# Second-layer row transpose: the DRAM round trip through `x1_cols` replaced by direct SBUF-to-SBUF DMAs, with the semaphore counts reworked

A Trainium2 kernel in raw Bass, reviewed for correctness before it was run.

## The reference

~~~python
import numpy as np
import jax
import jax.numpy as jnp
def _softmax(x, axis=-1):
    return jax.nn.softmax(x, axis=axis)
def _gelu(x):
    return jax.nn.gelu(x, approximate=True)
def _silu(x):
    return jax.nn.silu(x)
def _sigmoid(x):
    return jax.nn.sigmoid(x)
def _layernorm(x, axis=-1, eps=1e-05):
    m = jnp.mean(x, axis=axis, keepdims=True)
    v = jnp.var(x, axis=axis, keepdims=True)
    return (x - m) / jnp.sqrt(v + eps)
def _scatter_add(tgt, idx, src, axis=0):
    return tgt.at[idx].add(src)
def _segment_sum(src, seg, n):
    return jax.ops.segment_sum(src, seg, n)
kernel_name = 'mk_seq_preln_d1_jaxref_r2_2a0788'
def setup_inputs(seed: int=0):
    np.random.seed(seed)
    _w = jnp.asarray
    def _L0_attn_setup():
        import jax, jax.numpy as jnp
        import numpy as np
        B, N, D = (2, 4096, 512)
        H, Dh = (16, 64)
        P = H * Dh
        EPS = 1e-06
        DECAY_BIAS_SHIFT = 2.0
        def _elu_plus_one(x):
            return jax.nn.elu(x) + 1.0
        def _ssd_scan(q, k, v, a, eps):
            qT = jnp.moveaxis(q, 2, 0)
            kT = jnp.moveaxis(k, 2, 0)
            vT = jnp.moveaxis(v, 2, 0)
            aT = jnp.moveaxis(a, 2, 0)
            Bb, Hh, _, Dk = q.shape
            Dv = v.shape[-1]
            S0 = jnp.zeros((Bb, Hh, Dk, Dv), q.dtype)
            z0 = jnp.zeros((Bb, Hh, Dk), q.dtype)
            def step(carry, inp):
                S, z = carry
                qt, kt, vt, at = inp
                S = at[..., None, None] * S + kt[..., :, None] * vt[..., None, :]
                z = at[..., None] * z + kt
                num = jnp.einsum('bhk,bhkv->bhv', qt, S)
                den = jnp.einsum('bhk,bhk->bh', qt, z) + eps
                return ((S, z), num / den[..., None])
            _, outT = jax.lax.scan(step, (S0, z0), (qT, kT, vT, aT))
            return jnp.moveaxis(outT, 0, 2)
        key = jax.random.key(seed)
        ks = jax.random.split(key, 7)
        s_in = 1.0 / np.sqrt(D)
        s_out = 1.0 / np.sqrt(P)
        return {'x': jax.random.normal(ks[0], (B, N, D), jnp.float32), 'Wq': jax.random.normal(ks[1], (D, P), jnp.float32) * s_in, 'Wk': jax.random.normal(ks[2], (D, P), jnp.float32) * s_in, 'Wv': jax.random.normal(ks[3], (D, P), jnp.float32) * s_in, 'Wo': jax.random.normal(ks[4], (P, D), jnp.float32) * s_out, 'Wa': jax.random.normal(ks[5], (D, H), jnp.float32) * s_in, 'ba': jnp.zeros((H,), jnp.float32)}
    _L0_attn_in = _L0_attn_setup()
    def _L0_ffn_setup():
        import jax, jax.numpy as jnp
        import numpy as np
        B, S, K, N = (8, 4096, 512, 512)
        key = jax.random.key(seed)
        k1, k2, k3, k4 = jax.random.split(key, 4)
        x = jax.random.normal(k1, (B, S, K), dtype=jnp.float32)
        CB = jnp.clip(jnp.round(jax.random.normal(k2, (N, K), dtype=jnp.float32) * 42.0), -127.0, 127.0)
        SCB = jax.random.uniform(k3, (N,), dtype=jnp.float32, minval=0.5, maxval=2.0)
        bias = jax.random.normal(k4, (N,), dtype=jnp.float32) * 0.02
        return {'x': x, 'CB': CB, 'SCB': SCB, 'bias': bias}
    _L0_ffn_in = _L0_ffn_setup()
    _d = {'L0_attn_x': _L0_attn_in['x'], 'L0_attn_Wq': _L0_attn_in['Wq'], 'L0_attn_Wk': _L0_attn_in['Wk'], 'L0_attn_Wv': _L0_attn_in['Wv'], 'L0_attn_Wo': _L0_attn_in['Wo'], 'L0_attn_Wa': _L0_attn_in['Wa'], 'L0_attn_ba': _L0_attn_in['ba'], 'L0_ffn_CB': _L0_ffn_in['CB'], 'L0_ffn_SCB': _L0_ffn_in['SCB'], 'L0_ffn_bias': _L0_ffn_in['bias']}
    _x0 = _d['L0_attn_x']
    _d['L0_attn_x'] = jax.random.normal(jax.random.fold_in(jax.random.key(seed), 1), (4, 2048, 512), dtype=_x0.dtype)
    del _x0
    return _d
def reference(L0_attn_x, L0_attn_Wq, L0_attn_Wk, L0_attn_Wv, L0_attn_Wo, L0_attn_Wa, L0_attn_ba, L0_ffn_CB, L0_ffn_SCB, L0_ffn_bias):
    def _L0_attn_ref(x, Wq, Wk, Wv, Wo, Wa, ba):
        import jax, jax.numpy as jnp
        import numpy as np
        B, N, D = (2, 4096, 512)
        H, Dh = (16, 64)
        P = H * Dh
        EPS = 1e-06
        DECAY_BIAS_SHIFT = 2.0
        def _elu_plus_one(x):
            return jax.nn.elu(x) + 1.0
        def _ssd_scan(q, k, v, a, eps):
            qT = jnp.moveaxis(q, 2, 0)
            kT = jnp.moveaxis(k, 2, 0)
            vT = jnp.moveaxis(v, 2, 0)
            aT = jnp.moveaxis(a, 2, 0)
            Bb, Hh, _, Dk = q.shape
            Dv = v.shape[-1]
            S0 = jnp.zeros((Bb, Hh, Dk, Dv), q.dtype)
            z0 = jnp.zeros((Bb, Hh, Dk), q.dtype)
            def step(carry, inp):
                S, z = carry
                qt, kt, vt, at = inp
                S = at[..., None, None] * S + kt[..., :, None] * vt[..., None, :]
                z = at[..., None] * z + kt
                num = jnp.einsum('bhk,bhkv->bhv', qt, S)
                den = jnp.einsum('bhk,bhk->bh', qt, z) + eps
                return ((S, z), num / den[..., None])
            _, outT = jax.lax.scan(step, (S0, z0), (qT, kT, vT, aT))
            return jnp.moveaxis(outT, 0, 2)
        b, n, _ = x.shape
        q = (x @ Wq).reshape(b, n, H, Dh).transpose(0, 2, 1, 3)
        k = (x @ Wk).reshape(b, n, H, Dh).transpose(0, 2, 1, 3)
        v = (x @ Wv).reshape(b, n, H, Dh).transpose(0, 2, 1, 3)
        q = _elu_plus_one(q)
        k = _elu_plus_one(k)
        a = jax.nn.sigmoid(x @ Wa + ba + DECAY_BIAS_SHIFT)
        a = a.transpose(0, 2, 1)
        out = _ssd_scan(q, k, v, a, EPS)
        out = out.transpose(0, 2, 1, 3).reshape(b, n, P)
        return out @ Wo
    def _L0_ffn_ref(x, CB, SCB, bias):
        import jax, jax.numpy as jnp
        import numpy as np
        B, S, K, N = (8, 4096, 512, 512)
        out = jnp.einsum('bsk,nk->bsn', x, CB)
        out = out * (SCB * (1.0 / 127.0)) + bias
        return out
    x = L0_attn_x
    x = x + _L0_attn_ref(_layernorm(x, axis=-1), L0_attn_Wq, L0_attn_Wk, L0_attn_Wv, L0_attn_Wo, L0_attn_Wa, L0_attn_ba)
    x = x + _L0_ffn_ref(_layernorm(x, axis=-1), L0_ffn_CB, L0_ffn_SCB, L0_ffn_bias)
    return x
_drawn_inputs = setup_inputs
def setup_inputs(seed=0):
    import zlib
    import numpy as np
    out = dict(_drawn_inputs(seed))
    spreads = {'L0_attn_ba': (0.0, 0.522)}
    factors = {'L0_attn_Wq': 3.791, 'L0_ffn_bias': 30.734}
    for name, (base, spread) in spreads.items():
        noise = np.random.default_rng([zlib.crc32(name.encode()), seed]).standard_normal(out[name].shape)
        drawn = base * np.exp(spread * noise) if base else spread * noise
        out[name] = jnp.asarray(drawn.astype(out[name].dtype))
    for name, factor in factors.items():
        out[name] = (out[name] * factor).astype(out[name].dtype)
    return out
~~~

## The kernel before

This version passed the check below.

Parts that the change does not touch are left out, as marked.

~~~python
import concourse.bass as bass
from concourse import mybir
from contextlib import ExitStack
def gated_linear_attention_block(
    nc: bass.Bass,
    x: bass.AP,
    xT: bass.AP,
    Wq: bass.AP,
    Wk: bass.AP,
    Wv: bass.AP,
    Wo: bass.AP,
    Wa: bass.AP,
    ba: bass.AP,
    CBT: bass.AP,
    SCB: bass.AP,
    bias: bass.AP,
    out: bass.AP,
):
    fp32 = mybir.dt.float32
    fp32r = mybir.dt.float32r
    ALU = mybir.AluOpType
    ACT = mybir.ActivationFunctionType
    B, N, DM = x.shape
    P = Wq.shape[1]
    H = Wa.shape[1]
    DH = P // H
    E = DH + 1
    C = 128
    L = C // 2
    NC = B * N // C
    CB_ = N // C
    KT = DM // 128
    PT = P // 128
    U = 512
    NP = P // U
    NU = 3 * NP
    QT = U // (2 * C)
    NQ = PT // QT
    HU = U // DH
    GH = 4
    HH = 2 * GH
    GR = 32
    LN_EPS = 1e-5
    DEN_EPS = 1e-6
    SHIFT = 2.0
    FIRST, LAST = 4, NC - 4
    PE_FIRST, PE_LAST = 2, NC - 2
    x_rows = x.rearrange("b n d -> (b n) d")
    out_rows = out.rearrange("b n d -> (b n) d")
    xT_rows = xT.rearrange("q d c -> (q d) c")
    SQ = 32
    x1_cols = nc.dram_tensor("x1_cols", [NC, C * DM], fp32).ap()
    attn_cols = nc.dram_tensor("attn_cols", [NC, C * P], fp32).ap()
    decay_rows = nc.dram_tensor("decay_rows", [NC // 2, 4 * GR * L], fp32).ap()
    product_rows = nc.dram_tensor("product_rows", [NC, H * C], fp32).ap()
    norm_rows = nc.dram_tensor("norm_rows", [C, 4], fp32).ap()
    def slab(u):
        w = (Wq, Wk, Wv)[u * U // P]
        c = u * U % P
        return w[:, c:c + U].rearrange("(k p) n -> p k n", p=128)
    def row(eng, n):
        if isinstance(n, int):
            return n * C
        at = eng.snap(n * C)
        eng.compute_val(at)
        return at
    def exists(n):
        return not isinstance(n, int) or 0 <= n < NC
    def wait(eng, sem, value):
        if value is not None:
            eng.wait_ge(sem, value)
    def counts(eng, i, per, offsets):
        found = {}
        for d in offsets:
            if isinstance(i, int):
                found[d] = per * (i + d + 1) if i + d >= 0 else None
            else:
                found[d] = eng.snap(per * (i + d + 1))
                eng.compute_val(found[d])
        return found
    def steps(eng, step, first, last, looped=(FIRST, LAST)):
        for i in range(first, looped[0]):
            step(i, i // 2, i % 2)
        with eng.Fori(looped[0] // 2, looped[1] // 2) as r:
            for b in range(2):
                step(2 * r + b, r, b)
        for i in range(looped[1], last):
            step(i, i // 2, i % 2)
    with ExitStack() as ctx:
        def sb(name, shape, dt=fp32):
            return ctx.enter_context(nc.sbuf_tensor(name, shape, dt))
        def pb(name, banks=1):
            return ctx.enter_context(nc.psum_tensor(name, [128, 512 * banks], fp32))
        def sem(name):
            return ctx.enter_context(nc.semaphore(name))
        w_hi = sb("w_hi", [128, NU, KT, U], fp32r)
        w_lo = sb("w_lo", [128, NU, KT, U], fp32r)
        xT_hi = sb("xT_hi", [128, KT, 2 * C], fp32r)
        xT_lo = sb("xT_lo", [128, KT, 2 * C], fp32r)
        bias_b = sb("bias_b", [128, DM])
        at_rows = [sb(f"at_rows{b}", [128, P]) for b in range(2)]
        x_in = [sb(f"x_in{b}", [128, DM]) for b in range(2)]
        wa_raw = sb("wa_raw", [128, KT, H])
        wa = sb("wa", [128, KT, GR])
        xt = [sb(f"xt{b}", [128, DM]) for b in range(2)]
        xT_in = sb("xT_in", [128, KT, 2 * C])
        norm_b = bias_b[:, :].rearrange("p (c s a) -> p a s c", s=2, a=2)
# ... lines 108 to 133 left out
        D = sb("D", [128, H, L])
        M = sb("M", [128, 2, HH, L])
        S = [sb(f"S{b}", [128, PT, E]) for b in range(2)]
# ... lines 137 to 157 left out
        fT_hi, fT_lo = ([w[:, 3, 2 + b, :].rearrange("p (j c) -> p j c", c=C) for b in range(2)] for w in (w_hi, w_lo))
        fT_in = [t.rearrange("p (j c) -> p j c", c=C) for t in pieces(kT, 2)]
        x1t = pieces(D, 2)
        x1 = [t[:, :] for t in relu_t]
        x1b = [t[:, :] for t in exp_t]
# ... lines 163 to 172 left out
        G = [pb(f"G{b}") for b in range(2)]
        SC = pb("SC", 2)
        NUM = pb("NUM", 2)
        DS = pb("DS", 2)
        W = GH * E
        ZC = 512 - L
        TF = SC[:, :].rearrange("p (a x) -> p a x", a=2)[:, :, 0:KT * L]
        Y = [DS[:, 512:1024], DS[:, 0:512]]
        F = [NUM[:, 512:1024], NUM[:, 0:512]]
# ... lines 182 to 226 left out
        exp_q_ready = [sem(f"exp_q_ready{u}") for u in range(NQ)]
        k_ready = [sem(f"k_ready{j}") for j in range(NP)]
        q_ready = [sem(f"q_ready{u}") for u in range(NQ)]
        kT_ready = sem("kT_ready")
        kT_copied = [sem(f"kT_copied{a}") for a in range(2)]
        v_ready = [sem(f"v_ready{j}") for j in range(NP)]
        z_ready = sem("z_ready")
        logits_ready = sem("logits_ready")
        exp_z_ready = sem("exp_z_ready")
        one_exp_ready = sem("one_exp_ready")
        a_ready = sem("a_ready")
        pT_ready = sem("pT_ready")
        decay_ready = sem("decay_ready")
        decay_stored = sem("decay_stored")
        abc_loaded = [sem(f"abc_loaded{r}") for r in range(2)]
        pbc_loaded = [sem(f"pbc_loaded{r}") for r in range(2)]
        pc_ready = sem("pc_ready")
        D_ready = [sem(f"D_ready{r}") for r in range(2)]
        vw_ready = [sem(f"vw_ready{r}") for r in range(2)]
        qs_ready = [sem(f"qs_ready{r}") for r in range(2)]
        scores_ready = sem("scores_ready")
        M_ready = [sem(f"M_ready{r}") for r in range(2)]
        inter_ready = [sem(f"inter_ready{r}") for r in range(2)]
        num_ready = [sem(f"num_ready{r}") for r in range(2)]
        num_copied = [sem(f"num_copied{r}") for r in range(2)]
        delta_ready = [sem(f"delta_ready{r}") for r in range(2)]
        mid_ready = [sem(f"mid_ready{r}") for r in range(2)]
        carry_ready = [sem(f"carry_ready{r}") for r in range(2)]
        mid_scaled = [sem(f"mid_scaled{r}") for r in range(2)]
        state_ready = [sem(f"state_ready{r}") for r in range(2)]
        den_ready = [sem(f"den_ready{r}") for r in range(2)]
        rden_ready = [sem(f"rden_ready{r}") for r in range(2)]
        num_normal = [sem(f"num_normal{r}") for r in range(2)]
        attn_ready = [sem(f"attn_ready{r}") for r in range(2)]
        oT_hi_ready = [sem(f"oT_hi_ready{h}") for h in range(2)]
        oT_lo_ready = [sem(f"oT_lo_ready{h}") for h in range(2)]
        Y_ready = sem("Y_ready")
        x1_ready = sem("x1_ready")
        stats2_ready = sem("stats2_ready")
        moments2_ready = sem("moments2_ready")
        vareps2_ready = sem("vareps2_ready")
        rstd2_ready = sem("rstd2_ready")
        x1n_ready = sem("x1n_ready")
        x1b_ready = sem("x1b_ready")
        x1t_ready = sem("x1t_ready")
        x1t_stored = sem("x1t_stored")
        fT_loaded = sem("fT_loaded")
        fT_ready = sem("fT_ready")
        fT_hi_ready = sem("fT_hi_ready")
        fT_lo_ready = sem("fT_lo_ready")
        F_ready = sem("F_ready")
        y_ready = sem("y_ready")
        y_stored = sem("y_stored")
        block = ctx.enter_context(nc.Block())
        def xT_bank(s):
            return (SC, DS)[s][:, 0:512]
        def tokens(s):
            return slice(C * s, C * s + C)
        def tiles_of(bank):
            return bank.rearrange("p (k c) -> p k c", c=C)
        def stretch(a):
            return slice(L * a, L * a + L)
        def turned_in(b, r):
            return at_cols[b][:, r, :, :, :].rearrange("p a j t -> p j a t")
        def turned_out(t, r):
            return t[:, GH * r:GH * r + GH, :].rearrange("p j (a t) -> p j a t", a=2)
        def both_of(banks):
            return banks.rearrange("p a (j t) -> p a j t", t=L)
        def by_stretch(t):
            return t.rearrange("p j (a t) -> p a j t", a=2)
        def twos(r):
            return slice(GH * r, GH * (r + 1))
        def hs(r):
            return slice(HH * r, HH * (r + 1))
        def cols_of(n):
            return attn_cols[bass.ds(n, 1), :].rearrange("o (c r f b t) -> (o c) r f b t", c=2, r=2, f=SQ, t=L)
        def load_attn(eng, n, b):
            for a in range(2):
                for e in range(2):
                    eng.dma_start(at_cols[b][64 * e:64 * e + 64, :, a, :, :].rearrange("p r j t -> p r (j t)"),
                                  cols_of(n)[a ^ e, :, :, :, :]
                                  .rearrange("r f (h a j) t -> a (f h) r (j t)", h=2, a=2)[a]).then_inc(rows_loaded, 16)
        @block.sync
        def _(sp):
            for s in range(2):
                sp.dma_start(xt[s][:, :], x_rows[C * s:C * s + C, :]).then_inc(x_loaded[s], 16)
            for n, u in enumerate(order):
                for kt in range(KT):
                    sp.dma_start(raw[KT * n + kt], slab(u)[:, kt, :]).then_inc(raw_loaded[n], 16)
                if n == 0:
                    sp.dma_start(wa_raw[:, :, :], Wa.rearrange("(k p) h -> p k h", p=128)).then_inc(small_loaded, 16)
# ... lines 318 to 330 left out
            def ffn_weights():
                for r in range(2):
                    sp.wait_ge(D_ready[r], NC)
                sp.wait_ge(qs_ready[0], NC)
                sp.wait_ge(scores_ready, NC)
                sp.dma_start(scale, SCB.rearrange("(a n) -> a n", a=1).broadcast_to([128, DM]))\
                    .then_inc(scale_loaded, 16)
                for kt in range(KT):
                    sp.dma_start(raw_wf[kt], CBT[128 * kt:128 * kt + 128, :]).then_inc(wf_loaded, 16)
                sp.wait_ge(xT_normal, NC // 2 - 1)
                sp.dma_start(bias_b[:, :], bias.rearrange("(a n) -> a n", a=1).broadcast_to([128, DM]))\
                    .then_inc(bias_loaded, 16)
            def store_rows(r, n, count):
                here = chunk_at(n)
                sp.wait_ge(attn_ready[r], count)
                for c in range(2):
                    for half in range(2):
                        q = 64 * c + SQ * half
                        sp.dma_start(cols_of(here)[c, r, :, :, SQ * half:SQ * half + SQ],
                                     attn[q:q + SQ, U * r:U * r + U].rearrange("f (b t) -> f b t", t=SQ))\
                            .then_inc(attn_stored[r], 16)
            def load_x(n, b):
                sp.dma_start(x_in[b][:, :], x_rows[bass.ds(row(sp, n), C), :]).then_inc(xin_loaded, 16)
            def load(n, b):
                load_attn(sp, n, b)
                load_x(n, b)
            def chunk_at(n):
                if isinstance(n, int):
                    return n
# ... lines 360 to 362 left out
            def step(i, pair, b):
# ... lines 364 to 366 left out
                p80 = counts(sp, pair, 80, (1,))
                this_pair, next_pair = chunk_at(pair), chunk_at(pair + 1)
                this, coming = chunk_at(i), chunk_at(i + 1)
                def spread_decays(r, of_pair, c):
                    wait(sp, D_ready[r], one[0 - r])
                    for a in range(2):
                        at = GR * L * (2 * a + c) + HH * L * r
                        sp.dma_start(abc[64 * a:64 * a + 64, HH * L * r:HH * L * (r + 1)],
                                     decay_rows[bass.ds(of_pair, 1), at:at + HH * L].broadcast_to([64, HH * L]))\
                            .then_inc(abc_loaded[r], 16)
                def products(r, n):
                    wait(sp, qs_ready[r], one[0 - r])
                    wait(sp, pc_ready, one[0])
                    for e in range(2):
                        sp.dma_start(pbc[64 * e:64 * e + 64, twos(r), :],
                                     product_rows[bass.ds(n, 1), HH * C * r:HH * C * (r + 1)]
                                     .rearrange("a (t e c) -> e a t c", e=2, c=C)[e]
                                     .broadcast_to([64, GH, C])).then_inc(pbc_loaded[r], 16)
                def store_decays():
                    sp.wait_ge(decay_ready, pairs[1])
                    sp.dma_start(decay_rows[bass.ds(next_pair, 1), :].rearrange("o (g t) -> (o g) t", t=L),
                                 aT[:, :]).then_inc(decay_stored, 16)
                    for c in range(2):
                        n = chunk_at(i + 1 + c)
                        for a in range(2):
                            g = GR * (2 * a + c)
                            sp.dma_start(product_rows[bass.ds(n, 1), :].rearrange("o (h c) -> (o h) c", h=H)[:, L * a:L * a + L],
                                         pT[g:g + H, :]).then_inc(decay_stored, 16)
                    sp.wait_ge(decay_stored, p80[1])
                def load_rows():
                    for s in range(2):
                        later = row(sp, i + 3 + s)
                        sp.wait_ge(stats_ready, pairs[1])
                        sp.dma_start(xt[s][:, :], x_rows[bass.ds(later, C), :]).then_inc(x_loaded[s], 16)
                def load_columns():
                    sp.wait_ge(xT_lo_ready[1], pairs[1])
                    sp.wait_ge(z_ready, pairs[1])
                    at = (pair + 2) * DM
                    if not isinstance(pair, int):
                        at = sp.snap(at)
                        sp.compute_val(at)
                    sp.dma_start(xT_in[:, :, :], xT_rows[bass.ds(at, DM), :].rearrange("(k p) c -> p k c", p=128))\
                        .then_inc(xT_loaded, 16)
                def store_norm():
# ... lines 411 to 426 left out
                if b == 0 and exists(i + 1):
                    spread_decays(0, this_pair, 1)
                if b == 1 and exists(i + 3) and exists(i):
                    load_rows()
                if isinstance(i, int) and i == NC - 3:
                    output_weights(1)
                if isinstance(i, int) and i == NC:
                    sp.wait_ge(rows_loaded, 128)
                    for h in range(2):
                        sp.wait_ge(oT_lo_ready[h], 1)
                    load_attn(sp, 2, 0)
                    ffn_weights()
                if exists(i - 2):
                    store_rows(1, i - 2, one[-2])
                if b == 1 and exists(i):
                    products(1, this)
                if gates:
                    store_decays()
                    if not exists(i):
                        sp.wait_ge(w_lo_ready, KT)
                    spread_decays(0, next_pair, 0)
                    products(0, coming)
                    if exists(i + 3):
                        load_columns()
                if b == 0 and exists(i):
                    products(1, this)
                if b == 0 and exists(i + 1):
                    products(0, coming)
                if isinstance(i, int) and i == NC - 1:
                    sp.wait_ge(wo_lo_ready, KT + 2)
                    sp.wait_ge(rows_loaded, 64)
                    sp.wait_ge(xin_loaded, 16)
                    load(1, 1)
                if exists(i - 1):
                    store_rows(0, i - 1, one[-1])
                if isinstance(i, int) and i == NC - 4:
                    output_weights(0)
                if isinstance(i, int) and i == NC - 2:
                    for r in range(2):
                        sp.wait_ge(attn_stored[r], 64)
                    sp.wait_ge(wo_lo_ready, KT)
                    load(0, 0)
            steps(sp, step, -1, NC + 2)
            def step2(i, _, b):
                one = counts(sp, i, 1, (-3, -2, -1, 0))
                x16 = counts(sp, i, 16, (-3, 0))
                r64 = counts(sp, i, 64, (-2,))
                y16 = counts(sp, i, 16, (-4,))
                turning = exists(i - 2) and exists(i)
                if turning:
                    sp.wait_ge(x1t_ready, one[-2])
                    for g in range(4):
                        q = SQ * g
                        sp.dma_start(x1_cols[bass.ds(chunk_at(i - 1), 1), :]
                                     .rearrange("o (f b t) -> (o f) b t", f=SQ, t=C)[:, :, q:q + SQ],
                                     x1t[1 - b][q:q + SQ, :].rearrange("f (b t) -> f b t", t=SQ)).then_inc(x1t_stored, 16)
                if turning:
                    sp.wait_ge(x1t_stored, r64[-2])
                    if isinstance(i, int) and i == 2:
                        sp.wait_ge(scores_ready, NC + 1)
                    if exists(i - 3):
                        wait(sp, fT_loaded, x16[-3])
                        wait(sp, fT_lo_ready, one[-3])
                    sp.dma_start(fT_in[1 - b].rearrange("p j c -> p (j c)"),
                                 x1_cols[bass.ds(chunk_at(i - 1), 1), :].rearrange("o (p c) -> (o p) c", p=128))\
                        .then_inc(fT_loaded, 16)
                if exists(i + 1):
                    sp.wait_ge(xin_loaded, x16[0])
                    sp.wait_ge(x1_ready, one[-1])
                    load_x(chunk_at(i + 1), 1 - b)
                if exists(i - 3):
                    wait(sp, y_stored, y16[-4])
                    wait(sp, y_ready, one[-3])
                    sp.dma_start(out_rows[bass.ds(row(sp, i - 3), C), :], y[1 - b]).then_inc(y_stored, 16)
            steps(sp, step2, 1, NC + 3)
            sp.wait_ge(y_stored, 16 * NC)
        @block.gpsimd
        def _(pool):
            pool.memset(ident[:, :], 0.0).then_inc(blank, 1)
            pool.memset(eye8[:, :, :], 0.0).then_inc(blank, 1)
            pool.memset(keep[:, :], 1.0).then_inc(blank, 1)
            pool.memset(minus_half[:, :], -0.5)
            pool.memset(zeros[:, :], 0.0)
            pool.memset(minus_ba[:, :], -SHIFT)
            pool.memset(wa[:, :, H:GR], 0.0)
            for b in range(2):
                pool.memset(S[b][:, :, :], 0.0)
            pool.memset(S_part[:, :, :], 0.0)
            for b in range(2):
                pool.memset(v1[b][:, :, DH:E], 1.0)
            pool.wait_ge(blank, 3)
            pool.memset(keep[0:GR, 0:NC // 2:CB_ // 2], 0.0)
            pool.affine_select(out=ident[:, :], in_=ident[:, :], compare_op=ALU.not_equal, fill=1.0,
                               base=0, pattern=[[-1, 128]], channel_multiplier=1)
            pool.affine_select(out=eye8[:, :, :], in_=eye8[:, :, :], compare_op=ALU.not_equal, fill=1.0,
                               base=0, pattern=[[0, HH], [-1, L]], channel_multiplier=1).then_inc(blank, 1)
            pool.wait_ge(blank, 4)
            pool.affine_select(out=eye8[:, :, :], in_=eye8[:, :, :], compare_op=ALU.not_equal, fill=1.0,
                               base=-L, pattern=[[0, HH], [-1, L]], channel_multiplier=1).then_inc(consts_ready, 1)
            def inverse_deviation(count):
                pool.wait_ge(vareps_ready, count)
                pool.tensor_tensor(moments[:, :, 1], vareps[:, :], minus_half[:, :], ALU.pow).then_inc(rstd_ready, 1)
            def inverse_deviation2(count):
                pool.wait_ge(vareps2_ready, count)
                pool.tensor_tensor(rstd2[:, :], vareps2[:, :], minus_half[:, 0:1], ALU.pow).then_inc(rstd2_ready, 1)
            def step(i, pair, b):
                if b == 0 and exists(i + 2):
                    pairs = counts(pool, pair, 1, (0, 1))
                    p16 = counts(pool, pair, 16, (0,))
                    inverse_deviation(pairs[1])
                    x4 = xT_in[:, :, :].rearrange("p k (s c) -> p k s c", s=2)
# ... lines 538 to 560 left out
        def _(act):
# ... lines 562 to 669 left out
                if gates and not first:
                    exp_logits()
                if second:
                    act.wait_ge(v_unit_ready[0], 1)
                    act.activation(v1[0][:, hs(0), 0:DH], G1[:, :].rearrange("p (h d) -> p h d", h=HU), ACT.Copy)\
                        .then_inc(v_ready[0], 1)
                    split_hi(4)
                    split_hi(5)
                closing = isinstance(i, int) and i == NC - 2
                if closing:
                    output_weights_hi(0, range(KT))
                if exists(i):
                    k1_parts()
                    copy_v(1)
                if second:
                    chunk_decay(-1, None, 32, None)
                if gates:
                    if not first:
                        x_hi(1)
                    k0_parts()
                    if first:
                        split_hi(2)
                        exp_logits()
                    q_parts(0)
                    q_parts(1)
                    if first:
                        split_hi(3)
                    else:
                        chunk_decay(i, one, c32[1], c32[0])
                        copy_v(0)
                elif b == 1 and exists(i):
                    chunk_decay(i, one, None, c32[0])
                elif exists(i):
                    q_parts(2)
                    q_parts(3)
                    if closing:
                        output_weights_hi(1, range(KT, KT + 2))
                    k0_parts()
                    chunk_decay(i, one, c32[1], c32[0])
                    if closing:
                        output_weights_hi(1, range(KT + 2, PT))
                    copy_v(0)
            steps(act, step, -1, NC + 2)
            def step2(i, _, b):
                one = counts(act, i, 1, (-4, -1, 0))
                x16 = counts(act, i, 16, (-3,))
                r64 = counts(act, i, 64, (1,))
                def turned_hi(count, of):
                    act.wait_ge(fT_ready, count)
                    act.activation(by_stretch(fT_hi[of]), both_of(TF), ACT.Copy).then_inc(fT_hi_ready, 1)
                if exists(i + 1):
                    rows_hi(r64[1], one[-1], 1 - b)
                if isinstance(i, int) and i == 2:
                    turned_hi(1, 0)
                elif exists(i - 2):
                    act.wait_ge(fT_loaded, x16[-3])
                    if exists(i - 4):
                        wait(act, F_ready, one[-4])
                    act.activation(fT_hi[b], fT_in[b], ACT.Copy).then_inc(fT_hi_ready, 1)
                if exists(i + 2):
                    ahead = i + 2
                    if not isinstance(i, int):
                        ahead = act.snap(ahead)
                        act.compute_val(ahead)
                    if isinstance(i, int) and i == NC - 4:
                        for r in range(2):
                            act.wait_ge(attn_stored[r], 64 * NC)
                    for r in range(2):
                        act.wait_ge(oT_lo_ready[r], one[0])
                    load_attn(act, ahead, b)
                if isinstance(i, int) and i == 1:
                    ffn_weights_hi()
                if isinstance(i, int) and i == NC:
                    act.wait_ge(F_ready, NC - 2)
                    turned_hi(2, 1 - b)
            steps(act, step2, 1, NC + 1)
        @block.vector
        def _(dve):
            def x_stats(count16):
                for s in range(2):
                    dve.wait_ge(x_loaded[s], count16)
                    made = nc.vector.bn_stats(stats[:, s, :], xt[s][:, :])
                made.then_inc(stats_ready, 1)
            def x_moments(count):
                for s in range(2):
                    made = nc.vector.bn_aggr(moments[:, s, :], stats[:, s, :])
                made.then_inc(moments_ready, 1)
                dve.wait_ge(moments_ready, count)
                nc.vector.tensor_scalar(vareps[:, :], moments[:, :, 1], LN_EPS, None, ALU.add)\
                    .then_inc(vareps_ready, 1)
            def first_x_normal():
                dve.wait_ge(rstd_ready, 1)
                for s in range(2):
                    nc.vector.tensor_scalar(xt[s][:, :], xt[s][:, :], moments[:, s, 0:1], moments[:, s, 1:2],
                                            ALU.subtract, ALU.mult).then_inc(xn_ready, 1)
            def x_lo(s, count, whole):
                dve.wait_ge(xT_hi_ready[s], count)
                nc.vector.tensor_tensor(xT_lo[:, :, tokens(s)], whole, xT_hi[:, :, tokens(s)].bitcast(fp32),
                                        ALU.subtract).then_inc(xT_lo_ready[s], 1)
            def split_lo(n):
                for kt in range(KT):
# ... lines 771 to 828 left out
            def step(i, pair, b):
                one = counts(dve, i, 1, (-3, -2, -1, 0, 1))
                pairs = counts(dve, pair, 1, (-1, 0, 1, 2))
                x16 = counts(dve, pair, 16, (-1, 0, 1, 2))
                c32 = counts(dve, i, 32, (-1, 0, 1))
                a64 = counts(dve, i, 64, (-3, -2))
# ... lines 835 to 841 left out
                def elu_q(u, buffer):
                    dve.wait_ge(exp_q_ready[u], pairs[1] if b == 1 else pairs[0])
                    wait(dve, scores_ready, one[0])
                    wait(dve, qs_ready[u // 2], one[0] if b == 1 else one[-1])
                    nc.vector.scalar_tensor_tensor(qT[:, QT * u:QT * u + QT, :].rearrange("p k c -> p (k c)"),
# ... lines 847 to 881 left out
                def masked(r):
                    dve.wait_ge(scores_ready, one[0])
                    dve.wait_ge(D_ready[r], one[0 - r])
                    wait(dve, num_ready[r], one[-1 - r])
# ... lines 886 to 894 left out
                def normalised(r):
# ... lines 896 to 906 left out
                    dve.wait_ge(num_normal[r], one[-1 - r])
                    nc.vector.transpose(attn[:, U * r:U * r + U].rearrange("p (h b t) -> p h b t", h=2, t=SQ),
                                        num_sb[r][:, :, :, 0:DH].rearrange("p a j (f h) -> p h (a j) f", h=2))\
                        .then_inc(attn_ready[r], 1)
# ... lines 911 to 914 left out
                def decays():
# ... lines 916 to 920 left out
                    dve.wait_ge(a_ready, pairs[1])
                    nc.vector.tensor_tensor_scan(pT[:, :], aT[:, :], zeros[:, :], keep[:, bass.ds(pair + 1, 1)],
                                                 ALU.mult, ALU.add).then_inc(pT_ready, 1)
                    dve.wait_ge(pT_ready, pairs[1])
# ... lines 925 to 981 left out
                if gates:
# ... lines 983 to 987 left out
                    if normal:
                        x_stats(x16[2])
                        dve.wait_ge(stats_ready, pairs[2])
                        dve.wait_ge(norm_stored, x16[0])
                    elu_q(0, 0)
                    if normal:
                        x_moments(pairs[2])
                    elu_q(1, 1)
                    if first:
                        split_lo(3)
                        x_stats(x16[2])
                        dve.wait_ge(stats_ready, pairs[2])
                        x_moments(pairs[2])
                        split_lo(4)
                    decay_matrix(0)
                elif exists(i + 1):
                    elu_q(2, 1)
                    decay_matrix(0)
                    elu_q(3, 0)
                    if isinstance(i, int) and i == NC - 2:
                        output_weights_lo(range(KT, KT + 2))
                    elu_k(0, 1)
                for r in (1, 0):
                    if exists(i - r) and exists(i + 1 - r):
                        carried_on(r)
                if isinstance(i, int) and i == NC + 1:
                    residual(1, 16, 0)
                    residual_deviation(1)
                    dve.wait_ge(scale_loaded, 16)
                    nc.vector.tensor_scalar(scale, scale, 1.0 / 127.0, None, ALU.mult).then_inc(scaled, 1)
                    normalised(1)
            steps(dve, step, -1, NC + 2)
            def step2(i, _, b):
                one = counts(dve, i, 1, (-3, -2, -1, 0, 1))
                x16 = counts(dve, i, 16, (0,))
                y16 = counts(dve, i, 16, (-4,))
                r64 = counts(dve, i, 64, (-4,))
                def turned_lo(count, of):
                    dve.wait_ge(fT_hi_ready, count)
                    nc.vector.tensor_tensor(by_stretch(fT_lo[of]), both_of(TF), by_stretch(fT_hi[of]).bitcast(fp32),
                                            ALU.subtract).then_inc(fT_lo_ready, 1)
                if exists(i - 1):
                    residual_normal(one[-1], 1 - b)
                if isinstance(i, int) and i == 2:
                    turned_lo(1, 0)
                if exists(i - 2) and exists(i):
                    dve.wait_ge(x1n_ready, one[-1])
                    if exists(i - 4):
                        wait(dve, x1t_stored, r64[-4])
                    nc.vector.transpose(x1t[1 - b].rearrange("p (x b t) -> p x b t", x=4, t=SQ),
                                        x1n[1 - b].rearrange("p (b f x) -> p x b f", f=SQ, x=4)).then_inc(x1t_ready, 1)
                if exists(i + 1):
                    rows_lo(one[1], 1 - b)
                if exists(i - 3) and exists(i - 1):
                    dve.wait_ge(fT_hi_ready, one[-2])
                    nc.vector.tensor_tensor(fT_lo[b], fT_in[b], fT_hi[b].bitcast(fp32), ALU.subtract)\
                        .then_inc(fT_lo_ready, 1)
                if isinstance(i, int) and i == NC:
                    turned_lo(NC, 1 - b)
                if exists(i - 3):
                    dve.wait_ge(F_ready, one[-3])
                    dve.wait_ge(x1b_ready, one[-3])
                    if exists(i - 4):
                        wait(dve, y_stored, y16[-4])
                    nc.vector.tensor_tensor(y[1 - b], F[1 - b], x1b[1 - b], ALU.add).then_inc(y_ready, 1)
                if isinstance(i, int) and i == NC:
                    dve.wait_ge(y_ready, NC - 2)
                    with_bias(1 - b)
                if exists(i):
                    residual(one[0], x16[0], b)
                    if isinstance(i, int) and i == 1:
                        dve.wait_ge(bias_loaded, 16)
                    residual_deviation(one[0], 1 - b)
                if isinstance(i, int) and i == 1:
                    ffn_weights_lo()
            steps(dve, step2, 1, NC + 3)
        @block.tensor
        def _(pe):
            def transpose_x(s):
                pe.wait_ge(xn_ready, s + 1)
                for kt in range(KT):
                    made = nc.tensor.transpose(xT_bank(s)[:, C * kt:C * kt + C],
                                               xt[s][:, 128 * kt:128 * kt + 128], ident[:, :])
                made.then_inc(xnT_ready[s], 1)
            def warming(times):
                for _ in range(times):
                    nc.tensor.matmul(G[0][:, 0:128], ident[:, :], ident[:, :], start=True, stop=True)
            def halves_turned(to, j, rows):
                turned = []
                for a in range(2):
                    ps = slice(64 * a, 64 * a + 64)
                    turned.append(nc.tensor.transpose(to[a][:, L * j:L * j + L], rows[ps, 128 * j:128 * j + 128],
                                                      ident[ps, ps]))
                return turned
# ... lines 1082 to 1103 left out
            def step(i, pair, b):
# ... lines 1105 to 1208 left out
                def scores():
# ... lines 1210 to 1215 left out
                    for r in (1, 0):
                        if exists(i - r):
                            for j in range(GH):
                                for e in range(2):
                                    for a in range(2):
# ... lines 1221 to 1223 left out
                                        made = nc.tensor.matmul(SC[64 * a:64 * a + 64, at:at + L],
                                                                kT[ps, GH * r + j, ts],
                                                                qT[ps, GH * r + j, C * (b ^ r) + L * a:C * (b ^ r) + L * a + L],
                                                                start=True, stop=True)
                    made.then_inc(scores_ready, 1)
                def gate_logits():
                    if exists(i):
# ... lines 1231 to 1320 left out
            def step2(i, _, b):
                one = counts(pe, i, 1, (-4, -2, 0))
                def ffn_product(count, of):
                    pe.wait_ge(fT_lo_ready, count)
                    passes(F[of], (fT_hi[of], fT_lo[of]), (wf_hi, wf_lo), range(KT), KT).then_inc(F_ready, 1)
                def turn(count, of):
# ... lines 1327 to 1339 left out
                if isinstance(i, int) and i == NC:
                    pe.wait_ge(fT_lo_ready, 1)
                    turn(NC, 1 - b)
                if isinstance(i, int) and i == 2:
# ... lines 1344 to 1354 left out
def kernel(L0_attn_x, L0_attn_Wq, L0_attn_Wk, L0_attn_Wv, L0_attn_Wo, L0_attn_Wa, L0_attn_ba,
# ... lines 1356 to 1364 left out
    for name, a in ins.items():
        a = np.ascontiguousarray(a)
        arrays[f"in_{name}"] = a
        args[name] = nc.dram_tensor(f"in_{name}", a.shape, mybir.dt.from_np(a.dtype), kind="ExternalInput").ap()
    shape = arrays["in_x"].shape
    args["out"] = nc.dram_tensor("out_rows", shape, mybir.dt.float32, kind="ExternalOutput").ap()
# ... lines 1371 to 1374 left out
~~~

## The change

In the second phase, each normalised chunk of a `turning` trip is block-transposed by VectorE into `x1t` and must then be regrouped from 32 rows per block into the 128-partition layout `fT_in`. The old code did this with four stores to DRAM, a wait, and one load back. The new code issues four SBUF-to-SBUF DMAs that do the regrouping directly, which removes the DRAM tensor, the `x1t_stored` semaphore and one DMA latency per chunk. `fT_loaded` now rises by 64 per chunk and serves both as "fT_in is filled" and as "x1t has been read".

~~~diff
--- before.py
+++ after.py
@@ -48,9 +48,8 @@
     x_rows = x.rearrange("b n d -> (b n) d")
     out_rows = out.rearrange("b n d -> (b n) d")
     xT_rows = xT.rearrange("q d c -> (q d) c")
     SQ = 32
-    x1_cols = nc.dram_tensor("x1_cols", [NC, C * DM], fp32).ap()
     attn_cols = nc.dram_tensor("attn_cols", [NC, C * P], fp32).ap()
     decay_rows = nc.dram_tensor("decay_rows", [NC // 2, 4 * GR * L], fp32).ap()
     product_rows = nc.dram_tensor("product_rows", [NC, H * C], fp32).ap()
     norm_rows = nc.dram_tensor("norm_rows", [C, 4], fp32).ap()
@@ -268,9 +267,8 @@
         rstd2_ready = sem("rstd2_ready")
         x1n_ready = sem("x1n_ready")
         x1b_ready = sem("x1b_ready")
         x1t_ready = sem("x1t_ready")
-        x1t_stored = sem("x1t_stored")
         fT_loaded = sem("fT_loaded")
         fT_ready = sem("fT_ready")
         fT_hi_ready = sem("fT_hi_ready")
         fT_lo_ready = sem("fT_lo_ready")
@@ -468,29 +466,23 @@
                     load(0, 0)
             steps(sp, step, -1, NC + 2)
             def step2(i, _, b):
                 one = counts(sp, i, 1, (-3, -2, -1, 0))
-                x16 = counts(sp, i, 16, (-3, 0))
-                r64 = counts(sp, i, 64, (-2,))
+                x16 = counts(sp, i, 16, (0,))
+                r64 = counts(sp, i, 64, (-3,))
                 y16 = counts(sp, i, 16, (-4,))
                 turning = exists(i - 2) and exists(i)
                 if turning:
+                    if isinstance(i, int) and i == 2:
+                        sp.wait_ge(scores_ready, NC + 1)
+                    if exists(i - 3):
+                        wait(sp, fT_loaded, r64[-3])
+                        wait(sp, fT_lo_ready, one[-3])
                     sp.wait_ge(x1t_ready, one[-2])
                     for g in range(4):
                         q = SQ * g
-                        sp.dma_start(x1_cols[bass.ds(chunk_at(i - 1), 1), :]
-                                     .rearrange("o (f b t) -> (o f) b t", f=SQ, t=C)[:, :, q:q + SQ],
-                                     x1t[1 - b][q:q + SQ, :].rearrange("f (b t) -> f b t", t=SQ)).then_inc(x1t_stored, 16)
-                if turning:
-                    sp.wait_ge(x1t_stored, r64[-2])
-                    if isinstance(i, int) and i == 2:
-                        sp.wait_ge(scores_ready, NC + 1)
-                    if exists(i - 3):
-                        wait(sp, fT_loaded, x16[-3])
-                        wait(sp, fT_lo_ready, one[-3])
-                    sp.dma_start(fT_in[1 - b].rearrange("p j c -> p (j c)"),
-                                 x1_cols[bass.ds(chunk_at(i - 1), 1), :].rearrange("o (p c) -> (o p) c", p=128))\
-                        .then_inc(fT_loaded, 16)
+                        sp.dma_start(fT_in[1 - b][:, :, q:q + SQ],
+                                     x1t[1 - b][q:q + SQ, :].rearrange("f (b t) -> f b t", t=SQ)).then_inc(fT_loaded, 16)
                 if exists(i + 1):
                     sp.wait_ge(xin_loaded, x16[0])
                     sp.wait_ge(x1_ready, one[-1])
                     load_x(chunk_at(i + 1), 1 - b)
@@ -711,19 +703,18 @@
                     copy_v(0)
             steps(act, step, -1, NC + 2)
             def step2(i, _, b):
                 one = counts(act, i, 1, (-4, -1, 0))
-                x16 = counts(act, i, 16, (-3,))
-                r64 = counts(act, i, 64, (1,))
+                r64 = counts(act, i, 64, (-3, 1))
                 def turned_hi(count, of):
                     act.wait_ge(fT_ready, count)
                     act.activation(by_stretch(fT_hi[of]), both_of(TF), ACT.Copy).then_inc(fT_hi_ready, 1)
                 if exists(i + 1):
                     rows_hi(r64[1], one[-1], 1 - b)
                 if isinstance(i, int) and i == 2:
                     turned_hi(1, 0)
                 elif exists(i - 2):
-                    act.wait_ge(fT_loaded, x16[-3])
+                    act.wait_ge(fT_loaded, r64[-3])
                     if exists(i - 4):
                         wait(act, F_ready, one[-4])
                     act.activation(fT_hi[b], fT_in[b], ACT.Copy).then_inc(fT_hi_ready, 1)
                 if exists(i + 2):
@@ -1032,9 +1023,9 @@
                     turned_lo(1, 0)
                 if exists(i - 2) and exists(i):
                     dve.wait_ge(x1n_ready, one[-1])
                     if exists(i - 4):
-                        wait(dve, x1t_stored, r64[-4])
+                        wait(dve, fT_loaded, r64[-4])
                     nc.vector.transpose(x1t[1 - b].rearrange("p (x b t) -> p x b t", x=4, t=SQ),
                                         x1n[1 - b].rearrange("p (b f x) -> p x b f", f=SQ, x=4)).then_inc(x1t_ready, 1)
                 if exists(i + 1):
                     rows_lo(one[1], 1 - b)
~~~

## The check

The check is the build for the chip, then a run in the instruction-level simulator with its race detector on. The run must end, and the outputs must be finite and agree with the reference within bounds. The ways it can end:

A. it passes
B. a data race: two accesses to the same memory (SBUF, PSUM or DRAM) that nothing orders, a PSUM bank conflict among them
C. a semaphore race: a wait that different increments can meet, or an increment or clear that is not ordered with a wait and can change what the wait sees
D. deadlock or hang: instructions wait on each other for ever, whether the build finds the cycle, the simulator stops, or the run times out
E. NaN or inf turns up in an output or on the way
F. wrong values: finite, but they differ from the reference by more than the check allows
G. a read of memory that was never written or still holds another tile's data, or an access out of bounds
H. the build refuses the kernel: no space, an operand or instruction that the hardware rules do not allow, or a check of the builder such as low-precision accumulation
I. the chip stops the program with an error

## The review, before the run

NC is 4·2048/128 = 64. The regrouping runs while `turning` holds, for i = 2..63, which is 62 trips. Trip i handles chunk i−1 and writes `fT_in[1 - b]`.

**Layout.**
- The old store put `x1t[q+f, 32·blk+t]` at DRAM index 2048f + 128·blk + q + t. The old load put index 512p + 128j + c into `fT_in[p, j, c]`. So p = 4f + blk//4, j = blk%4 and c = q+t.
- The new destination is [128, 4, 32] and the source is [32, 16, 32]. Both hold 16384 elements.
- In flat order, 128p + 32j + t = 512f + 32·blk + t gives the same p and j.
- With the transpose's `"p (b f x) -> p x b f"`, partition p and piece j hold feature 128j + p. The four values of q cover all 128 tokens.

**Differing DMA shapes.** This is the least trusted place. Every other DMA shown has the same shape on both sides, and the old load flattened `p j c -> p (j c)` to match.
- If the builder demands equal shapes, it refuses this one. It would also refuse if it split both sides to a common 32×4×4×32 and limited the dimensions.
- In favour, the Trainium skill's "DMA: Bandwidth & Descriptors" picks the engine count from the slowest dimension of each pattern separately, so the two patterns need not agree. Here 128 and 32 give 16 engines.
- Neither side steps partitions in a later dimension. Both sides move 128-byte runs of the dtype the old route already carried without a cast.

**`fT_loaded` counts.** After SP trip i the total is 64(i−1).
- SP waits `r64[-3]` = 64(i−2) before trip i, so the previous trip's four DMAs have landed. At most one group of four is in flight, and no wait can be met by a mixture of trips.
- ACT at trip i reads `fT_in[b]`, filled by SP trip i−1, and waits 64(i−2), the exact total. Its last trip, i = 64, waits 64·62 = 3968, which is the final count.
- DVE at trip i overwrites `x1t[1 - b]`, last read by SP trip i−2, and waits `r64[-4]` = 64(i−3), also exact. At i = 2 and 3 the two buffers are fresh and no wait is needed.

**`fT_in` reuse.** SP trip i overwrites the buffer that ACT and DVE read at trip i−1. `fT_lo_ready` stands at i−2 after that trip, and `one[-3]` = i−2. DVE waited on `fT_hi_ready` first, so ACT's read is covered too. The earlier life of the storage as `kT` is closed by `sp.wait_ge(scores_ready, NC + 1)` at i = 2, still ahead of the first DMA.

**Four concurrent DMAs.** They read disjoint partition bands and write disjoint, interleaved columns. `load_attn` already has interleaved SBUF writes in flight together in `at_cols`, so this form passed before.

**Read after write on `x1t`.** `sp.wait_ge(x1t_ready, one[-2])` asks for i−1, which is DVE trip i's own increment. It still precedes the DMAs.

**Deadlock.** SP now waits on `fT_lo_ready` before `x1t_ready`. The former comes from DVE trip i−1 and the latter from DVE trip i, so the order follows DVE's program. DVE trip i needs SP trip i−2. That trip needs at most DVE trip i−2 for `x1t_ready`, and the tail before it needs `y_ready` from DVE trip i−3. ACT trip i needs SP trip i−1, which needs DVE trip i−1's transpose. No cycle appears.

**Keys and leftovers.** SP uses `x16[0]` and `r64[-3]`, ACT uses `r64[-3]` and `r64[1]`, and DVE uses `r64[-4]`. All are requested from `counts`. The visible users of `x1_cols` and `x1t_stored` are all gone. A leftover in hidden lines is unlikely, since PE's `step2` asks for no 16- or 64-fold counts.

**Numerics and initialisation.** The same bytes arrive by a shorter route, and all 128×512 elements of `fT_in` are written each trip.

Chances: A 0.78, B 0.04, C 0.02, D 0.02, E 0.01, F 0.03, G 0.01, H 0.08, I 0.01.

Forecast: A.

## The result

The version passed the check. It also gave the right result on a Trainium2 chip.

## An earlier try

An earlier version of this change failed with a semaphore race:

~~~text
SemaphoreRace: SP (I-661) increments semaphore 231:fT_loaded from 64 to 80 and is not ordered after Activation (I-1426)'s wait for it >= 64, which can be met by SP (I-652) (incremented it to 16), SP (I-653) (incremented it to 32), SP (I-654) (incremented it to 48), SP (I-655) (incremented it to 64) and also by SP (I-653) (incremented it to 32), SP (I-654) (incremented it to 48), SP (I-655) (incremented it to 64) and this update: on hardware the wait may pass after either.
~~~

From that version to this one:

~~~diff
--- before.py
+++ after.py
@@ -462,24 +462,26 @@
                 if isinstance(i, int) and i == NC - 2:
                     for r in range(2):
                         sp.wait_ge(attn_stored[r], 64)
                     sp.wait_ge(wo_lo_ready, KT)
                     load(0, 0)
             steps(sp, step, -1, NC + 2)
             def step2(i, _, b):
                 one = counts(sp, i, 1, (-3, -2, -1, 0))
                 x16 = counts(sp, i, 16, (0,))
+                r64 = counts(sp, i, 64, (-3,))
                 y16 = counts(sp, i, 16, (-4,))
                 turning = exists(i - 2) and exists(i)
                 if turning:
                     if isinstance(i, int) and i == 2:
                         sp.wait_ge(scores_ready, NC + 1)
                     if exists(i - 3):
+                        wait(sp, fT_loaded, r64[-3])
                         wait(sp, fT_lo_ready, one[-3])
                     sp.wait_ge(x1t_ready, one[-2])
                     for g in range(4):
                         q = SQ * g
                         sp.dma_start(fT_in[1 - b][:, :, q:q + SQ],
                                      x1t[1 - b][q:q + SQ, :].rearrange("f (b t) -> f b t", t=SQ)).then_inc(fT_loaded, 16)
                 if exists(i + 1):
                     sp.wait_ge(xin_loaded, x16[0])
                     sp.wait_ge(x1_ready, one[-1])
~~~

## Which parts matter

Each of these was run through the same check:

- the change without its part at lines 472 to 477 (from `x16 = counts(sp, i, 16, (-3, 0))`) of the kernel before: failed with a semaphore race ("SemaphoreRace: SP (I-659) increments semaphore 231:fT_loaded from 64 to 80 and is not ordered after Activation (I-1424)'s wait for it >= 64, which can be met by SP (I-651) (incremented it to 16), SP (I-652) (incremented it to 32), SP (I-653) (incremented it to 48), SP (I-654) (incremented it to 64) and also by SP (I-652) (incremented it to 32), SP (I-653) (incremented it to 48), SP (I-654) (incremented it to 64) and this update: on hardware the wait may pass after either.")

## Why

**The count of `fT_loaded`.** This place decided the result. Each `turning` trip now raises the semaphore by 4·16 = 64, and ACT and DVE wait for whole multiples of 64. That is safe only if no later group can add to the count while an earlier group is still landing. The line that ensures it is `wait(sp, fT_loaded, r64[-3])`, which holds SP at 64(i−2) before trip i issues anything.

The earlier try lacked only that wait and its `r64` count, and it failed. In its message, I-652 to I-655 raise the count to 16, 32, 48 and 64, so they are the four DMAs of trip 2. I-661 takes it from 64 to 80, so it is the first of trip 3. By count, the ACT wait for 64 belongs to trip 3. Three landed DMAs of trip 2 plus one of trip 3 also make 64, so ACT could read `fT_in[1]` with one 32-token piece missing.

**Why `fT_lo_ready` did not cover this.** The earlier try already had `wait(sp, fT_lo_ready, one[-3])`. At trip 3 it asks for 1, and that first increment comes from `turned_lo(1, 0)`, which reads `TF` and not `fT_in`. In later trips it shows that DVE trip i−1 finished with the fill of SP trip i−2. It says nothing of the fill from trip i−1. It protects the buffer being overwritten, not the shared count.

The run with the part at lines 472 to 477 left out dropped the `scores_ready`, `fT_loaded` and `fT_lo_ready` waits together. It stopped on the same race. It therefore does not test the other two waits separately; their effect is not run.

**Reuse of `x1t`.** DVE trip i overwrites the buffer that SP trip i−2 read. It waits with `wait(dve, fT_loaded, r64[-4])`, which is 64(i−3), the exact total after that trip. With one group in flight, that value means all four bands have been read. A 16-fold count there was not run.

**Reuse of `fT_in`.** SP trip i fills the buffer consumed in trip i−1, and `fT_lo_ready` at i−2 closes it. DVE waited for `fT_hi_ready` before that subtraction, so ACT's read is covered too.

**The end of the loop.** There are 62 turning trips, so the final count is 3968. ACT trip 64 waits for exactly 64·62.

**Layout.** The destination `fT_in[1 - b][:, :, q:q + SQ]` is [128, 4, 32] and the source is [32, 16, 32]. Walked in order, 512f + 32·blk + t equals 128p + 32j + t with p = 4f + blk//4 and j = blk%4. That is the placement the old route through `x1_cols` gave. The build accepted the unequal shapes, and the values were right in the simulator and on the chip.

**Not settled.** No run removes the `scores_ready` or `fT_lo_ready` wait alone, varies the 64-fold waits on ACT or DVE, or measures time.

## On a chip

The version gave the right result on a Trainium2 chip, so the unequal DMA shapes and the counts held there at least once. A correct chip run alone would not have cleared the earlier try, because that race depends on which DMA parts land first. The Trainium skill's "DMA: Bandwidth & Descriptors" reports stale data on trn2 when two in-flight DMAs share one semaphore.

## The review in hindsight

The forecast was right. The step that decided it was under `fT_loaded` counts: "SP waits `r64[-3]` = 64(i−2) before trip i, so the previous trip's four DMAs have landed. At most one group of four is in flight, and no wait can be met by a mixture of trips." The earlier try, which lacked exactly that wait, failed on exactly such a mixture.

The review put its least trust in the unequal DMA shapes and gave the refused build 0.08. The build accepted them. The evidence shows that the `fT_loaded` wait was a line the change could not lose.

One small gap is in the deadlock paragraph. "DVE trip i needs SP trip i−2" is true of the transpose, but the subtraction in the same DVE trip waits for `fT_hi_ready`. That leads through ACT trip i to SP trip i−1. Those DMAs need the transpose of DVE trip i−1, which is already past, so no cycle arises and the conclusion stands.

## What to carry to other kernels

When one DMA per trip becomes several on the same semaphore, check that the issuing engine waits for the full count of the previous group before it issues the next. Unless something else orders the two groups, some increments of one and some of the next can add up to a consumer's threshold. A "consumer has finished" semaphore on a double-buffered tile is no substitute unless the count waited for covers the last fill: it may speak of the fill before last, or in the first trips of a fill that came by another path. Write out the first two or three trips with real numbers to see which increment meets each wait.
